# A change to a kernel

A Trainium2 kernel in raw Bass. Each change is traced through the code before it is run; then its result is given, and at the end why.

## The inputs

From the reference program:

~~~python
kernel_name = 'mk_seq_preln_d1_jaxref_r4_d73c2d'
_drawn_inputs = setup_inputs
def setup_inputs(seed: int=0):
    np.random.seed(seed)
    _w = jnp.asarray
    def _L0_attn_setup():
        import jax, jax.numpy as jnp
        import numpy as np
        D_MODEL = 256
        NUM_HEADS = 16
        B, S = (1, 1024)
        key = jax.random.key(seed)
        kx, kq, kk, kv, ko = jax.random.split(key, 5)
        std = (1.0 / D_MODEL) ** 0.5
        def trunc(k):
            return std * jax.random.truncated_normal(k, -3.0, 3.0, (D_MODEL, D_MODEL), dtype=jnp.float32)
        return {'x': jax.random.normal(kx, (B, S, D_MODEL), dtype=jnp.float32), 'W_Q': trunc(kq), 'W_K': trunc(kk), 'W_V': trunc(kv), 'W_O': trunc(ko)}
    _L0_attn_in = _L0_attn_setup()
    def _L0_ffn_setup():
        import jax, jax.numpy as jnp
        import numpy as np
        HIDDEN = 256
        MOE_FF = 128
        SHARED_FF = 704
        NUM_EXPERTS = 16
        TOP_K = 2
        NORM_TOPK = True
        key = jax.random.key(seed)
        ks = jax.random.split(key, 8)
        s = 0.02
        return {'layer_input': jax.random.normal(ks[0], (1, 512, HIDDEN), dtype=jnp.float32), 'gate_w': jax.random.normal(ks[1], (NUM_EXPERTS, HIDDEN), dtype=jnp.float32) * s, 'w_gate_up': jax.random.normal(ks[2], (NUM_EXPERTS, HIDDEN, 2 * MOE_FF), dtype=jnp.float32) * s, 'w_down': jax.random.normal(ks[3], (NUM_EXPERTS, MOE_FF, HIDDEN), dtype=jnp.float32) * s, 'shared_w_gate': jax.random.normal(ks[4], (SHARED_FF, HIDDEN), dtype=jnp.float32) * s, 'shared_w_up': jax.random.normal(ks[5], (SHARED_FF, HIDDEN), dtype=jnp.float32) * s, 'shared_w_down': jax.random.normal(ks[6], (HIDDEN, SHARED_FF), dtype=jnp.float32) * s, 'shared_gate_w': jax.random.normal(ks[7], (1, HIDDEN), dtype=jnp.float32) * s}
    _L0_ffn_in = _L0_ffn_setup()
    _d = {'L0_attn_x': _L0_attn_in['x'], 'L0_attn_W_Q': _L0_attn_in['W_Q'], 'L0_attn_W_K': _L0_attn_in['W_K'], 'L0_attn_W_V': _L0_attn_in['W_V'], 'L0_attn_W_O': _L0_attn_in['W_O'], 'L0_ffn_gate_w': _L0_ffn_in['gate_w'], 'L0_ffn_w_gate_up': _L0_ffn_in['w_gate_up'], 'L0_ffn_w_down': _L0_ffn_in['w_down'], 'L0_ffn_shared_w_gate': _L0_ffn_in['shared_w_gate'], 'L0_ffn_shared_w_up': _L0_ffn_in['shared_w_up'], 'L0_ffn_shared_w_down': _L0_ffn_in['shared_w_down'], 'L0_ffn_shared_gate_w': _L0_ffn_in['shared_gate_w']}
    _x0 = _d['L0_attn_x']
    _d['L0_attn_x'] = jax.random.normal(jax.random.fold_in(jax.random.key(seed), 1), (8, 512, 256), dtype=_x0.dtype)
    del _x0
    return _d
def setup_inputs(seed=0):
    import zlib
    import numpy as np
    out = dict(_drawn_inputs(seed))
    spreads = {}
    factors = {'L0_ffn_gate_w': 7.261,
     'L0_ffn_w_gate_up': 6.734,
     'L0_ffn_w_down': 6.73,
     'L0_ffn_shared_w_gate': 4.117,
     'L0_ffn_shared_w_up': 4.06,
     'L0_ffn_shared_w_down': 4.078,
     'L0_ffn_shared_gate_w': 8.0}
    for name, (base, spread) in spreads.items():
        noise = np.random.default_rng([zlib.crc32(name.encode()), seed]).standard_normal(out[name].shape)
        drawn = base * np.exp(spread * noise) if base else spread * noise
        out[name] = jnp.asarray(drawn.astype(out[name].dtype))
    for name, factor in factors.items():
        out[name] = (out[name] * factor).astype(out[name].dtype)
    return out
~~~

## The kernel

This version passes the check below. Parts that the changes do not touch are left out, as marked.

~~~python
import concourse.bass as bass
from concourse import mybir
from contextlib import ExitStack
P = 128
B, S, D = 8, 512, 256
H, DH = 16, 16
DK = D // P
TB = S // P
NT = B * TB
HU = 8
GH = 4
UNITS = H // HU
GROUPS = HU // GH
STRIP = P // GH
# ... lines 15 to 18 left out
SCALE = float(DH) ** -0.5
HALVES = 2
SLOTS_U = HU // HALVES
PARTS = 4
ROWS = P // HALVES
# ... lines 24 to 54 left out
def steps_of_batch(it):
    before, this, after = it >= 1, it < B, it + 1 < B
# ... lines 57 to 60 left out
    steps += phase_steps(it, 0, this, before, {(0, 1): only(before, ("oT", (old, 1))),
                                               (0, 3): only(after, ("xT", (new, 0)), ("xT", (new, 1))),
                                               (1, 0): only(after, ("Q", (new, 0))),
                                               (1, 1): only(after, ("K", (new, 0))),
                                               (1, 3): only(before, ("PV", (old, 2)))})
    steps += only(before, ("PV", (old, 3))) + only(this, ("mT", (it, 0)))
    steps += only(after, ("Q", (new, 1))) + only(before, ("oT", (old, 2)), ("oT", (old, 3))) + only(after, ("K", (new, 1)))
    steps += phase_steps(it, 1, this, this, {(0, 1): only(before, ("oTT", (old, 0)), ("oTT", (old, 1))),
                                             (0, 3): only(before, ("O", (old, 0)), ("O", (old, 1)), ("moments_x1", old)),
                                             (1, 0): only(after, ("V", (new, 0))) + only(it == B - 1, ("W", 0)),
                                             (1, 1): only(after, ("V", (new, 1))),
                                             (1, 2): only(it + 2 < B, ("moments_x", it + 2)) + only(it == B - 1, ("W", 1)),
                                             (1, 3): only(this, ("PV", (it, 0)))})
    steps += only(it == B - 1, ("W", 2), ("W", 3)) + only(it >= 2, ("R", old - 1))
    steps += only(before, ("x2T", (old, 0)), ("x2T", (old, 1))) + only(this, ("oT", (it, 0)), ("mT", (it, 1)))
    steps += only(before, ("L", (old, 0)), ("L", (old, 1)))
    steps += only(it == B, ("W", 4), ("W", 5), ("R", old))
    return steps
START_STEPS = [("moments_x", 0)] + [(kind, (0, k)) for kind, k in
                                    (("xT", 0), ("xT", 1), ("Q", 0), ("K", 0), ("Q", 1), ("K", 1), ("V", 0), ("V", 1))] + [("moments_x", 1)]
EMPTIED_BY = {"xT": "dve", "Q": "dve", "K": "dve", "max": "dve", "mT": "act", "V": "act", "oT": "dve", "oTT": "dve",
              "O": "dve", "x2T": "act", "L": "dve"}
BANKS_OF = {"S": HALVES, "PV": 1}
SPLIT_STEPS = ("xT", "Q", "K", "oTT")
class Schedule:
    def __init__(self):
        self.batches = [START_STEPS] + [steps_of_batch(it) for it in range(B + 1)]
        self.steps = [step for part in self.batches for step in part]
        self.place = {step: n for n, step in enumerate(self.steps)}
        assert len(self.place) == len(self.steps)
        self.banked = [(*step, n) for step in self.steps for n in range(BANKS_OF.get(step[0], step[0] in EMPTIED_BY))]
        self.banked_place = {step: n for n, step in enumerate(self.banked)}
# ... lines 93 to 104 left out
    def bank(self, kind, which, n=0):
        return self.banked_place[kind, which, n] % BANKS
    def freed(self, kind, which, n=0):
        if kind == "S":
            b, u, g, p = which
            return "exp", HALVES * (PAIRS * (GROUPS * (UNITS * b + u) + g) + p) + n + 1
        if kind == "PV":
            return "copy", UNITS * GROUPS * which[0] + which[1] + 1
        return EMPTIED_BY[kind], self.upto(EMPTIED_BY[kind], kind, which)
    def bank_before(self, kind, which, n=0):
        place = self.banked_place[kind, which, n] - BANKS
        return self.freed(*self.banked[place]) if place >= 0 else None
def is_number(value, *which):
    return isinstance(value, int) and value in which
class Chain:
    def __init__(self, engine, sem):
        self.engine, self.sem, self.n = engine, sem, 0
    def step(self, instruction):
        instruction.then_inc(self.sem, 1)
        self.n += 1
    def wait(self):
        self.engine.wait_ge(self.sem, self.n)
class Ticks(Chain):
# ... lines 128 to 130 left out
    def tick(self):
        if self.n:
            self.wait()
        self.step(self.tiny())
# ... lines 135 to 139 left out
def build_attention(nc, ctx, ident, stacks, projected, w_lo, x, wq, wk, wv, wo, gates, shared_up, shared_down, logits_all, top, index,
                    qk_dram, x1_dram, xn2_dram, xg_dram):
# ... lines 142 to 147 left out
    def sem(name):
        return ctx.enter_context(nc.semaphore(name))
# ... lines 150 to 159 left out
    even = stacks[:, :].rearrange("p (n s t) -> p n s t", n=2 * UNITS, s=SLOTS_U)
    qk = projected[:, :].rearrange("p (u op part t) -> p u op part t", u=UNITS, op=2, part=2)
    qk_sb = [qk[:, u] for u in range(UNITS)]
    q_st = [[even[:, 2 * u], sb(f"q_st{u}", [P, SLOTS_U, S], f32r)] for u in range(UNITS)]
    k_st = [[even[:, 2 * u + 1], sb(f"k_st{u}", [P, SLOTS_U, S], f32r)] for u in range(UNITS)]
    up_parts, down_parts, stage, xn_f, _ = ffn_views(stacks, projected, w_lo)
    chunks = []
    for src, (hi, lo) in ((shared_up, up_parts), (shared_down, down_parts)):
        width = FF if src is shared_up else EW
        for first in range(0, src.shape[1], width):
            cols = slice(first, first + width)
            chunks.append((src[:, cols], hi[:, cols], lo[:, cols]))
    assert len(chunks) == 6
    v_aug = [sb(f"v_aug{n}", [P, TB, H, STRIP], f32) for n in range(2)]
    probs = sb("probs", [P, GROUPS, PAIRS * PAIR], f32)
    wstage = probs[:, 0, 0:4 * DK * D].rearrange("p (n k d) -> p n k d", n=4, k=DK)
    const_rows = probs[0:P // PARTS, 1, 0:2 * SLOTS_U * S].rearrange("p (op n) -> p op n", op=2)
    neg_max = [sb(f"neg_max{u}", [P, TB, HU], f32) for u in range(UNITS)]
    max_row = [sb(f"max_row{u}", [HU, S], f32r) for u in range(UNITS)]
    o_raw = sb("o_raw", [P, 2, S], f32)
    inverse = sb("inverse", [P, TB, GH], f32)
    o_tok = sb("o_tok", [P, TB, D], f32)
    oT_hi, oT_lo = sb("oT_hi", [P, DK, S], f32r), sb("oT_lo", [P, DK, S], f32r)
    x1 = sb("x1", [P, TB, D], f32)
    xn2 = sb("xn2", [P, TB, D], f32)
    x2T = sb("x2T", [P, DK, S], f32)
    stats = [sb(f"stats{n}", [P, TB, 6], f32) for n in range(2)]
    mean_var = [sb(f"mean_var{n}", [P, TB, 2], f32) for n in range(2)]
    rstd = [sb(f"rstd{n}", [P, TB], f32) for n in range(2)]
    pool_scratch, dve_scratch = sb("pool_scratch", [1, 1], f32), sb("dve_scratch", [1, 1], f32)
# ... lines 190 to 195 stand in the diff
    moments_done = [sem(f"moments_done{n}") for n in range(2)]
    rstd_done, xn_done, xn2_done = sem("rstd_done"), sem("xn_done"), sem("xn2_done")
    work_ready = sem("work_ready")
    freed = {"act": sem("freed_by_act"), "dve": sem("freed_by_dve")}
# ... lines 200 to 205 stand in the diff
    emptied = {**freed, "exp": exp_done, "copy": o_copied}
    x1_out, xn2_out = sem("x1_out"), sem("xn2_out")
    shared_in, shared_hi, shared_lo = [sem("shared_in0"), sem("shared_in1")], sem("shared_hi"), sem("shared_lo")
    first_in = sem("first_in")
    dve_chain, pool_chain, dve_ticks, pool_ticks = (sem(n) for n in ("dve_chain", "pool_chain", "dve_ticks", "pool_ticks"))
    x_v = x.rearrange("b (t p) d -> b p t d", p=P)
    x1_v = x1_dram.rearrange("(b t p) d -> b p t d", b=B, p=P)
    xn2_v = xn2_dram.rearrange("(b t p) d -> b p t d", b=B, p=P)
    plan = Schedule()
    Q_PARTS, K_PARTS = (0, 0, 1), (0, 1, 0)
    WRITES_U, READS_U = 6, 2
# ... lines 217 to 223 stand in the diff
        cols = tile[:, u * P:(u + 1) * P]
        return cols.rearrange("p (h d s) -> p h d s", h=HALVES, d=DH) if n < 2 else cols
    def weight_source(n, k, u):
        cols = wstage[:, n, k, u * P:(u + 1) * P]
        return cols.rearrange("p (s h d) -> p h d s", h=HALVES, d=DH) if n < 2 else cols
# ... lines 229 to 237 stand in the diff
                for n, part in enumerate(parts):
                    sp.dma_start(rows[:, :, n, :], qk_sb[u][:, op, part].bitcast(f32)).then_inc(stack_out, 16)
        def stack_back(b, u):
            sp.wait_ge(stack_out, 16 * WRITES_U * (UNITS * b + u + 1))
            if b == 0 and u == 0:
                sp.wait_ge(const_rows_out, 32 * UNITS)
            if b >= 2:
                sp.wait_ge(scores_ready, GROUPS * PAIRS * (UNITS * (b - 2) + u + 1))
            for op, dst in enumerate((q_st[u][b % 2], k_st[u][b % 2])):
                sp.dma_start(dst[:, :, :].bitcast(f32), qk_dram[u, op]).then_inc(stack_in[u], 16)
        def max_rows(b, u):
            sp.wait_ge(freed["act"], plan.freed("mT", (b, u))[1])
            for half in range(HALVES):
                row = half * ROWS + PART_M
                sp.dma_start(q_st[u][b % 2][row:row + 1].bitcast(f32).rearrange("o s t -> o (s t)"),
                             max_row[u][half * SLOTS_U:(half + 1) * SLOTS_U, :].bitcast(f32)).then_inc(max_row_in[u], 16)
        def zero_rows(n):
            if n == 0:
                sp.wait_ge(zeros_made, 1)
            sp.dma_start(xg_dram[n * 4:(n + 1) * 4].rearrange("t p d -> p t d"), zeros[:, :].unsqueeze(1).to_broadcast([P, 4, D])).then_inc(zero_rows_out, 16)
        def shared_weights(n):
            src, hi, _ = chunks[n]
            if n == 0:
                sp.wait_ge(scores_ready, GROUPS * PAIRS * UNITS * (B - 1))
                sp.wait_ge(stack_out, 16 * WRITES_U * UNITS * B)
            if n >= 2:
                sp.wait_ge(shared_lo, n - 1)
            sp.dma_start(stage[:, n % 2, 0:src.shape[1]], src).then_inc(shared_in[n % 2], 16)
        def body(it):
            before, this, after = it >= 1, it < B, it + 1 < B
            if it + 2 < B:
                sp.wait_ge(xn_done, it + 2)
                sp.dma_start(xb[:, :, :], x_v[it + 2]).then_inc(x_in, 16)
            if before:
                if it >= 2:
                    sp.wait_ge(x1_out, 16 * (it - 1))
                    sp.wait_ge(xn2_done, it - 1)
                sp.dma_start(x1[:, :, :], x_v[it - 1]).then_inc(xres_in, 16)
            if after:
                stack_out_of_sbuf(it + 1, 0)
            if this:
                max_rows(it, 0)
            if it == B - 1:
                shared_weights(0)
                shared_weights(1)
                sp.wait_ge(xn2_out, 16)
                sp.dma_start(xn_f, xn2_v[0]).then_inc(first_in, 16)
            if after:
                stack_back(it + 1, 0)
                stack_out_of_sbuf(it + 1, 1)
                stack_back(it + 1, 1)
            if before:
                sp.wait_ge(freed["dve"], plan.freed("O", (it - 1, 1))[1])
                sp.dma_start(x1_v[it - 1], x1[:, :, :]).then_inc(x1_out, 16)
            for n in range(it * 3, min(it * 3 + 3, ZERO_DMAS)):
                zero_rows(n)
            if it == B - 1:
                shared_weights(2)
                shared_weights(3)
            if this:
                max_rows(it, 1)
            if it == B:
                shared_weights(4)
                shared_weights(5)
            if before:
                sp.wait_ge(xn2_done, it)
                sp.dma_start(xn2_v[it - 1], xn2[:, :, :]).then_inc(xn2_out, 16)
        sp.dma_start(xb[:, :, :], x_v[0]).then_inc(x_in, 16)
        for n, w in enumerate((wq, wk, wv, wo)):
            sp.dma_start(wstage[:, n], w).then_inc(weights_in[n], 16)
        sp.dma_start(gates_sb[:, :, :], gates).then_inc(gates_in, 16)
        sp.wait_ge(rows_made, 2)
        for u in range(UNITS):
            for op in range(2):
                sp.dma_start(qk_dram[u, op].rearrange("(hd n) s t -> n hd (s t)", n=PARTS)[PART_M], const_rows[:, op]).then_inc(const_rows_out, 16)
# ... lines 313 to 320 stand in the diff
        sp.wait_ge(xn2_out, 16 * B)
        sp.wait_ge(zero_rows_out, 16 * ZERO_DMAS)
        sp.wait_ge(first_in, 16)
    @block.gpsimd
    def _(pool):
        chain = Chain(pool, pool_chain)
        ticks = Ticks(pool, pool_ticks, lambda: pool.tensor_tensor(out=pool_scratch[:, 0:1], in0=minus_half[0:1, 0:1],
                                                                   in1=minus_half[0:1, 0:1], op=ALU.add))
        def layer_norm(n, source, target, apply=True):
            mv = mean_var[n]
            chain.step(pool.tensor_scalar(out=rstd[n][:, :], in0=mv[:, :, 1], scalar1=EPS, scalar2=None, op0=ALU.add))
            chain.wait()
            power = pool.tensor_tensor(out=rstd[n][:, :], in0=rstd[n][:, :], in1=minus_half[:, :], op=ALU.pow)
            if not apply:
                power.then_inc(rstd_done, 1)
                return
            chain.step(power)
            chain.wait()
            ticks.tick()
            for t in range(TB):
                out = pool.tensor_scalar(out=target[:, t, :], in0=source[:, t, :], scalar1=mv[:, t, 0:1],
                                         scalar2=rstd[n][:, t:t + 1], op0=ALU.subtract, op1=ALU.mult)
            return out
        def masks(b, group):
            G, g = b * UNITS * GROUPS + group, group % GROUPS
            for p in range(PAIRS):
# ... lines 347 to 349 left out
                for first_col, step, number in [[(0, BANK, 2)], [(0, BANK, 2), (3 * P, BANK, 2)], [(0, 2 * P, 4)]][(p >= 2) + (p >= 4)]:
                    diagonal = v.rearrange("p (k n) -> p k n", n=step)[:, :, first_col:first_col + P]
# ... lines 352 to 354 left out
        def norm_x(b):
            pool.wait_ge(moments_done[0], b + 1)
            ticks.tick()
            pool.wait_ge(work_ready, plan.upto("ready", "xT", (b - 1, 1)))
            layer_norm(0, xb, xn).then_inc(xn_done, 1)
        def norm_x1(b):
            pool.wait_ge(moments_done[1], b + 1)
            if b:
                pool.wait_ge(xn2_out, 16 * b)
                pool.wait_ge(work_ready, plan.upto("ready", "x2T", (b - 1, 1)))
            ticks.tick()
            if b < B - 1:
                layer_norm(1, x1, xn2).then_inc(xn2_done, 1)
            else:
                layer_norm(1, x1, xn2, apply=False)
        chain.step(pool.memset(minus_half[:, :], -0.5))
        chain.step(pool.memset(ident[:, :], 0.0))
        chain.step(pool.memset(ident16[:, :], 0.0))
        chain.step(pool.memset(mask16[:, :], 0.0))
        chain.wait()
        for m in (ident, ident16):
            chain.step(pool.affine_select(out=m[:, :], in_=m[:, :], compare_op=ALU.not_equal, fill=1.0, base=0,
                                          pattern=[[-1, P]], channel_multiplier=1))
        chain.step(pool.affine_select(out=mask16[:, :], in_=mask16[:, :], compare_op=ALU.is_ge, fill=NEG, base=0,
                                      pattern=[[-1, P]], channel_multiplier=1))
# ... lines 380 to 389 stand in the diff
            pool.wait_ge(shared_hi, n + 1)
            pool.tensor_tensor(out=lo, in0=stage[:, n % 2, 0:hi.shape[1]], in1=hi.bitcast(f32), op=ALU.subtract).then_inc(shared_lo, 1)
        for it in range(B + 1):
            if it + 1 < B:
                norm_x(it + 1)
            if it >= 1:
                masks(it - 1, 2)
                masks(it - 1, 3)
            if it < B:
                masks(it, 0)
            if it >= 1:
                norm_x1(it - 1)
            if it == B - 1:
                shared_lower(0)
                shared_lower(1)
            if it < B:
                masks(it, 1)
            if it == B - 1:
                shared_lower(2)
                shared_lower(3)
        shared_lower(4)
        shared_lower(5)
    @block.scalar
    def _(act):
        def split_weights(n):
            act.wait_ge(weights_in[n], 16)
            for k in range(DK):
                for u in range(UNITS):
                    act.activation(weight_view(w_hi[:, n, k], n, u), weight_source(n, k, u), ACT.Copy).then_inc(w_hi_made, 1)
        def step(kind, which):
            if kind in EMPTIED_BY and kind not in ("max", "oT", "O", "L"):
                act.wait_ge(work_ready, plan.upto("ready", kind, which))
                bank = ps_w[:, plan.bank(kind, which), :]
            if kind == "xT":
                act.activation(xT_hi[:, which[1], :], bank, ACT.Copy).then_inc(hi_done, 1)
            elif kind == "Q":
                if which[0]:
                    act.wait_ge(stack_out, 16 * WRITES_U * (UNITS * (which[0] - 1) + which[1] + 1))
# ... lines 428 to 433 stand in the diff
                b, u = which
                if b:
                    act.wait_ge(max_row_in[u], rows_ready(b - 1))
                act.activation(max_row[u][:, :], bank[0:HU, :], ACT.Copy).then_inc(freed["act"], 1)
            elif kind == "V":
                b, n = which
                act.activation(v_aug[b % 2][:, 2 * n:2 * n + 2, :, 0:DH], bank.rearrange("p (t h d) -> p t h d", t=2, h=H), ACT.Copy)\
                   .then_inc(freed["act"], 1)
            elif kind == "x2T":
                act.activation(x2T[:, which[1], :], bank, ACT.Copy).then_inc(freed["act"], 1)
            elif kind == "S":
                b, u, g, p = which
                G = GROUPS * (UNITS * b + u) + g
                if p == 0 and G >= GROUPS:
                    act.wait_ge(pv_done, G - GROUPS + 1)
                act.wait_ge(scores_ready, PAIRS * G + p + 1)
                for half in range(HALVES):
                    act.activation(probs[:, g, p * PAIR + half * BANK:p * PAIR + (half + 1) * BANK],
                                   ps_w[:, plan.bank(kind, which, half), :], ACT.Exp).then_inc(exp_done, 1)
            elif kind == "PV":
                b, group = which
                G = UNITS * GROUPS * b + group
                act.wait_ge(pv_done, G + 1)
                if G >= 2:
                    act.wait_ge(work_ready, plan.upto("ready", "oT", ((G - 2) // (UNITS * GROUPS), (G - 2) % (UNITS * GROUPS))))
                act.activation(o_raw[:, G % 2, :], ps_w[:, plan.bank(kind, which), :], ACT.Copy).then_inc(o_copied, 1)
            elif kind == "W":
                hi = chunks[which][1]
                act.wait_ge(shared_in[which % 2], 16 * (which // 2 + 1))
                act.activation(hi, stage[:, which % 2, 0:hi.shape[1]], ACT.Copy).then_inc(shared_hi, 1)
        for n in range(4):
            split_weights(n)
        for part in plan.batches:
            for kind, which in part:
                step(kind, which)
    @block.vector
    def _(dve):
        ticks = Ticks(dve, dve_ticks, lambda: dve.memset(dve_scratch[:, :], 0.0))
        chain = Chain(dve, dve_chain)
# ... lines 473 to 477 left out
        def moments(n, source):
            for t in range(TB):
                chain.step(dve.bn_stats(out=stats[n][:, t, :], in_=source[:, t, :]))
            chain.wait()
# ... lines 482 to 485 left out
        def lower(kind, which, hi_part, lo_part, scale=1.0):
            dve.wait_ge(hi_done, plan.upto("hi", kind, which))
            dve.scalar_tensor_tensor(out=lo_part, in0=ps_w[:, plan.bank(kind, which), :], scalar=scale,
                                     in1=hi_part.bitcast(f32), op0=ALU.mult, op1=ALU.subtract).then_inc(freed["dve"], 1)
        def step(kind, which):
            if kind in ("max", "oT", "O", "L"):
                dve.wait_ge(work_ready, plan.upto("ready", kind, which))
                bank = ps_w[:, plan.bank(kind, which), :]
            if kind == "xT":
                lower(kind, which, xT_hi[:, which[1], :], xT_lo[:, which[1], :])
            elif kind == "Q":
                lower(kind, which, qk_sb[which[1]][:, 0, 0, :], qk_sb[which[1]][:, 0, 1, :], SCALE)
            elif kind == "K":
                lower(kind, which, qk_sb[which[1]][:, 1, 0, :], qk_sb[which[1]][:, 1, 1, :])
            elif kind == "oTT":
                lower(kind, which, oT_hi[:, which[1], :], oT_lo[:, which[1], :])
            elif kind == "max":
                b, u, n, half = which
                qt, heads = MAX_JOBS[n]
                width, first = (qt + 1) * P, half * SLOTS_U + heads[0]
                dve.tensor_reduce(out=neg_max[u][:, qt, first:first + len(heads)],
                                  in_=bank[:, 0:len(heads) * width].rearrange("p (h n) -> p h n", h=len(heads)),
                                  axis=AX.X, op=ALU.max, negate=True).then_inc(freed["dve"], 1)
            elif kind == "oT":
                dve.wait_ge(freed["dve"], plan.before("dve", kind, which))
                v = bank.rearrange("p (t h c) -> p t h c", t=TB, h=GH)
                chain.step(dve.reciprocal(inverse[:, :, :], v[:, :, :, DH]))
                chain.wait()
                head = which[1] * GH
                dve.tensor_tensor(out=o_tok[:, :, head * DH:(head + GH) * DH].rearrange("p t (h d) -> p t h d", h=GH), in0=v[:, :, :, 0:DH],
                                  in1=inverse[:, :, :].unsqueeze(3).to_broadcast([P, TB, GH, DH]), op=ALU.mult).then_inc(freed["dve"], 1)
            elif kind == "O":
# ... lines 518 to 520 left out
                dve.tensor_tensor(out=x1[:, 2 * n:2 * n + 2, :], in0=bank.rearrange("p (t d) -> p t d", t=2),
                                  in1=x1[:, 2 * n:2 * n + 2, :], op=ALU.add).then_inc(freed["dve"], 1)
            elif kind == "moments_x":
                dve.wait_ge(x_in, 16 * (which + 1))
                moments(0, xb)
            elif kind == "moments_x1":
                dve.wait_ge(freed["dve"], plan.freed("O", (which, 1))[1])
                moments(1, x1)
                if which == B - 1:
                    dve.wait_ge(rstd_done, 2)
                    normalised(1, x1, xn2, xn2_done)
            elif kind == "L":
                b, n = which
                dve.tensor_copy(logits_all[:, b * TB + 2 * n:b * TB + 2 * n + 2, :],
                                bank[:, 0:2 * LOGITS].rearrange("p (t e) -> p t e", t=2)).then_inc(freed["dve"], 1)
            elif kind == "R":
                dve.wait_ge(freed["dve"], plan.freed("L", (which, 1))[1])
                for t in range(which * TB, (which + 1) * TB):
                    chain.step(dve.max(out=top[:, t, :], in_=logits_all[:, t, 0:E]))
                chain.wait()
                for t in range(which * TB, (which + 1) * TB):
                    chain.step(dve.max_index(out=index[:, t, :], in_max=top[:, t, :], in_values=logits_all[:, t, 0:E]))
        def split_weights(n):
            for k in range(DK):
                for u in range(UNITS):
# ... lines 546 to 551 stand in the diff
        dve.wait_ge(rstd_done, 1)
        normalised(0, xb, xn, xn_done)
        for n in range(2, 4):
            split_weights(n)
        for kind, which in START_STEPS[1:]:
            step(kind, which)
        for part in plan.batches[1:]:
            for kind, which in part:
                step(kind, which)
    @block.tensor
    def _(pe):
        def bank_for(kind, which, n=0):
            if (earlier := plan.bank_before(kind, which, n)) is not None:
                pe.wait_ge(emptied[earlier[0]], earlier[1])
            return ps_w[:, plan.bank(kind, which, n), :]
        def transposed(kind, which, source):
            out, k = bank_for(kind, which), which[1]
            for t in range(TB):
                made = pe.transpose(out[:, t * P:(t + 1) * P], source[:, t, k * P:(k + 1) * P], ident[:, :])
            made.then_inc(work_ready, 1)
        def project_qk(kind, which):
            out, n, u = bank_for(kind, which), ("Q", "K").index(kind), which[1]
            cols = slice(u * P, (u + 1) * P)
            for k in range(DK):
                made = exact_product(pe, out, (w_hi[:, n, k, cols], w_lo[:, n, k, cols]), (xT_hi[:, k, :], xT_lo[:, k, :]),
                                     start=k == 0, stop=k == DK - 1)
            made.then_inc(work_ready, 1)
        def project_tokens(kind, which, parts, n):
            out = bank_for(kind, which)
            for t in (2 * which[1], 2 * which[1] + 1):
                for k in range(DK):
                    made = exact_product(pe, out[:, (t % 2) * D:(t % 2 + 1) * D], tuple(v[:, k, t * P:(t + 1) * P] for v in parts),
                                         (w_hi[:, n, k, :], w_lo[:, n, k, :]), start=k == 0, stop=k == DK - 1)
            made.then_inc(work_ready, 1)
        def max_pair(b, u, n):
# ... lines 587 to 593 stand in the diff
                    rows = slice(half * ROWS, (half + 1) * ROWS)
                    pe.matmul(outs[half][:, i * width:(i + 1) * width], q_st[u][b % 2][rows, slot, qt * P:(qt + 1) * P],
                              k_st[u][b % 2][rows, slot, 0:width], start=i == 0, stop=False)
            for out in outs:
                blocks = out[:, 0:len(heads) * width].rearrange("p (h n) -> p h n", h=len(heads))[:, :, width - P:width]
                pe.matmul(blocks, ident16[:, :], mask16[:, :].unsqueeze(1).to_broadcast([P, len(heads), P]), start=False, stop=True)\
                  .then_inc(work_ready, 1)
        def score_pair(b, u, g, p):
            outs = [bank_for("S", (b, u, g, p), half) for half in range(HALVES)]
            if g == 0 and p == 0:
                pe.wait_ge(max_row_in[u], rows_ready(b))
            for kt in range(TB):
                for hh in range(GH):
                    pair, col, width = block_of(hh, kt)
                    if pair == p:
                        slot, half = divmod(g * GH + hh, HALVES)
                        rows = slice(half * ROWS, (half + 1) * ROWS)
                        made = pe.matmul(outs[half][:, col % BANK:col % BANK + width], k_st[u][b % 2][rows, slot, kt * P:(kt + 1) * P],
                                         q_st[u][b % 2][rows, slot, kt * P:S], start=True, stop=True)
            made.then_inc(scores_ready, 1)
        def p_v(b, group):
            G, g = UNITS * GROUPS * b + group, group % GROUPS
            out = bank_for("PV", (b, group))
            pe.wait_ge(mask_done, PAIRS * (G + 1))
            for kt in range(TB):
                for hh in range(GH):
                    pair, col, width = block_of(hh, kt)
                    made = pe.matmul(out[hh * STRIP:(hh + 1) * STRIP, kt * P:S], v_aug[b % 2][:, kt, group * GH + hh, :],
                                     probs[:, g, pair * PAIR + col:pair * PAIR + col + width], start=kt == 0, stop=kt == TB - 1)
            made.then_inc(pv_done, 1)
        def max_rows(b, u):
            out = bank_for("mT", (b, u))
            pe.wait_ge(freed["dve"], plan.freed("max", (b, u, len(MAX_JOBS) - 1, HALVES - 1))[1])
# ... lines 627 to 629 left out
        def step(kind, which):
# ... lines 631 to 634 left out
            elif kind in ("Q", "K"):
                if kind == "Q" and which[1] == 0:
                    pe.wait_ge(freed["dve"], plan.freed("xT", (which[0], 1))[1])
# ... lines 638 to 647 left out
            elif kind == "PV":
                b, group = which
                if group == 0:
                    pe.wait_ge(freed["act"], plan.freed("V", (b, 1))[1])
                p_v(b, group)
            elif kind == "oT":
                G = UNITS * GROUPS * which[0] + which[1]
# ... lines 655 to 657 left out
                    made = pe.transpose(out[:, t * P:(t + 1) * P], o_raw[:, G % 2, t * P:(t + 1) * P], ident[:, :])
                made.then_inc(work_ready, 1)
            elif kind == "oTT":
                if which[1] == 0:
                    pe.wait_ge(freed["dve"], plan.freed("oT", (which[0], 3))[1])
                transposed(kind, which, o_tok)
            elif kind == "O":
                if which[1] == 0:
                    pe.wait_ge(freed["dve"], plan.freed("oTT", (which[0], 1))[1])
                project_tokens(kind, which, (oT_hi, oT_lo), 3)
            elif kind == "x2T":
                if which[1] == 0:
                    pe.wait_ge(xn2_done, which[0] + 1)
                transposed(kind, which, xn2)
            elif kind == "L":
                if which[1] == 0:
                    pe.wait_ge(freed["act"], plan.freed("x2T", (which[0], 1))[1])
                out = bank_for(kind, which)
                for t in (2 * which[1], 2 * which[1] + 1):
                    for k in range(DK):
                        made = pe.matmul(out[:, (t % 2) * LOGITS:(t % 2 + 1) * LOGITS], x2T[:, k, t * P:(t + 1) * P], gates_sb[:, k, :],
# ... lines 679 to 684 stand in the diff
            if (kind, which) == ("V", (0, 0)):
                pe.wait_ge(w_lo_made, 4 * DK * UNITS)
            step(kind, which)
        for part in plan.batches[1:]:
            for kind, which in part:
                step(kind, which)
FF = 704
FT = (FF + P - 1) // P
FF_LAST = FF - (FT - 1) * P
F = 128
EW = DK * 2 * F + D
UP_COLS, DOWN_COLS = DK * 2 * FF, FT * D
MOE_TILES = (2 * B * S + E * (P - 1)) // P
MOE_TILES += -MOE_TILES % 4
MOE_TILES += -MOE_TILES % 8
TILE_PAIRS = MOE_TILES // 2
FOUR = 4
assert TILE_PAIRS % FOUR == 0
X_BANK, UP_BANK, H_BANK, Y_BANK = 0, 2, 4, 6
RANK_BANK, COUNT_BANK = 6, 7
RANK_READ = 4
SLOTS = MOE_TILES * P
HALF = B // 2
PER = E // HALF
assert PER % 2 == 0 and PER == TB
def ffn_views(stacks, projected, w_lo):
    up_hi, up_lo, down_hi = stacks[:, 0:UP_COLS], stacks[:, UP_COLS:2 * UP_COLS], stacks[:, 2 * UP_COLS:2 * UP_COLS + DOWN_COLS]
    down_lo = w_lo[:, 0:3].rearrange("p n k d -> p (n k d)")
    stage, rows, others = (projected[:, a:b].bitcast(mybir.dt.float32)
                           for a, b in ((0, 2 * EW), (2 * EW, 2 * EW + TB * D), (2 * EW + TB * D, 2 * EW + 2 * TB * D)))
    return ((up_hi, up_lo), (down_hi, down_lo), stage.rearrange("p (two n) -> p two n", two=2),
            rows.rearrange("p (t d) -> p t d", t=TB), others.rearrange("p (t d) -> p t d", t=TB))
def build_ffn(nc, ctx, stacks, projected, w_lo, logits_all, top, index, slots, experts_of_four, weight, gate, x1_dram, xn2_dram, xg_dram, yg_dram, y1_dram,
# ... lines 718 to 722 left out
    def sem(name):
        return ctx.enter_context(nc.semaphore(name))
    (up_hi, up_lo), (down_hi, down_lo), stage, xn, x1 = ffn_views(stacks, projected, w_lo)
    ex = sb("ex", [P, E, 2, EW], f32r)
    places, first = {}, 2 * EW + 2 * TB * D
    for name, size in (("iota_e", E), ("iota_t", MOE_TILES), ("index_f", NT * 2), ("args", 2 * NT), ("exps", 2 * NT), ("total", E),
                       ("tiles_f", E), ("tiles_to", E), ("tiles_from", E), ("base", E), ("slot_f", 2 * NT), ("expert_f", MOE_TILES)):
        places[name] = projected[:, first:first + size].bitcast(f32)
        first += size
# ... lines 732 to 773 left out
    rows = lambda d: d.rearrange("(b t p) d -> b p t d", p=P, t=TB)
    x1_v, xn2_v, y1_v = rows(x1_dram), rows(xn2_dram), rows(y1_dram)
# ... lines 776 to 792 left out
    def expert(e, part, lo, hi):
        return ex[:, e, part, lo:hi] if isinstance(e, int) else ex[:, bass.ds(e, 1), part, lo:hi].rearrange("p o n -> p (o n)")
# ... lines 795 to 798 left out
    def _(sp):
# ... lines 800 to 859 left out
        sp.wait_ge(x1_left, 16 * B)
    @block.gpsimd
    def _(pool):
# ... lines 863 to 878 left out
        for n in range(NT):
# ... lines 880 to 882 left out
            if t == 3 and 1 <= b < B - 1:
# ... lines 884 to 973 left out
    def _(dve):
        chain = Chain(dve, routing_steps)
        def do(instruction):
            chain.step(instruction)
            chain.wait()
# ... lines 979 to 981 left out
        def choices():
            do(dve.tensor_copy(index_f[:, :, :], index[:, :, 0:2]))
            dve.wait_ge(consts_done, 5)
            for c in range(2):
                chain.step(dve.tensor_tensor(out=hot[:, c], in0=iota_e[:, :].unsqueeze(1).to_broadcast([P, NT, E]),
                                             in1=index_f[:, :, c].unsqueeze(2).to_broadcast([P, NT, E]), op=ALU.is_equal))
            chain.wait()
            dve.tensor_tensor(out=both[:, :, :], in0=hot[:, 0], in1=hot[:, 1], op=ALU.add).then_inc(choices_ready, 1)
        def weights():
# ... lines 991 to 993 left out
            chain.step(dve.tensor_copy(weight[:, 0, :], args[:, 0, :]))
            chain.step(dve.tensor_tensor(out=weight[:, 1, :], in0=exps[:, 0, :], in1=args[:, 0, :], op=ALU.mult))
            chain.step(dve.tensor_copy(gate[:, :], args[:, 1, :]))
        def places_in_expert():
            dve.wait_ge(counts_ready, 1)
            chain.step(dve.tensor_copy(rank, ps[:, RANK_BANK, :].rearrange("p (t e) -> p t e", t=NT)))
            dve.tensor_copy(counts, ps[:, COUNT_BANK, :].rearrange("p (t e) -> p e t", t=NT)).then_inc(counts_left, 1)
            dve.wait_ge(counts_left, 1)
            chain.wait()
# ... lines 1003 to 1017 left out
        def chosen_slots():
            for c in range(2):
                chain.step(dve.tensor_tensor(out=hot[:, c], in0=hot[:, c], in1=slot_of, op=ALU.mult))
            chain.wait()
            for c in range(2):
                chain.step(dve.tensor_reduce(out=slot_f[:, c, :], in_=hot[:, c], axis=AX.X, op=ALU.add))
            chain.wait()
            dve.tensor_copy(slots[:, :, :], slot_f[:, :, :]).then_inc(slots_ready, 1)
        def experts_of_tiles():
            some = MOE_TILES // 2
            for first in (0, some):
                do(dve.tensor_tensor(out=passed, in0=iota_t[:, first:first + some].unsqueeze(2).to_broadcast([P, some, E]),
                                     in1=tiles_to[:, :].unsqueeze(1).to_broadcast([P, some, E]), op=ALU.is_ge))
                do(dve.tensor_reduce(out=expert_f[:, first:first + some], in_=passed, axis=AX.X, op=ALU.add))
# ... lines 1032 to 1147 left out
    def _(pe):
# ... lines 1149 to 1162 left out
        def shared(b, more):
            pe.wait_ge(xT_split, (b + 1) * DK)
            for j in range(FT):
                pe.wait_ge(h_done, b * FT + max(j - 1, 0))
                for i in range(2 if j < FT - 1 else 1):
                    col = (2 * j + i) * P
                    for k in range(DK):
                        at = slice(k * 2 * FF + col, k * 2 * FF + col + P)
# ... lines 1171 to 1204 left out
        def gate_and_up(q, n, chosen):
            pe.wait_ge(m_xT_split, q + 1)
            for i in range(2 * DK):
                t, k = divmod(i, DK)
                last = exact_product(pe, ps[:, UP_BANK + n % 2, t * 2 * F:(t + 1) * 2 * F],
                                     tuple(v[:, n % 2, i * P:(i + 1) * P] for v in (xgT_hi, xgT_lo)),
                                     tuple(expert(chosen[t], part, k * 2 * F, (k + 1) * 2 * F) for part in range(2)),
# ... lines 1212 to 1218 left out
        def project_down(q, n, chosen):
# ... lines 1220 to 1222 left out
            for t in range(2):
                last = exact_product(pe, ps[:, Y_BANK + n % 2, t * D:(t + 1) * D],
                                     tuple(v[:, n % 2, t * P:(t + 1) * P] for v in (hT_hi, hT_lo)),
                                     tuple(expert(chosen[t], part, DK * 2 * F, EW) for part in range(2)), start=True, stop=True)
# ... lines 1227 to 1263 left out
def block_program(nc, x, wq, wk, wv, wo, gates, shared_up, shared_down, experts, out):
    f32, i32 = mybir.dt.float32, mybir.dt.int32
    dram = lambda name, shape: nc.dram_tensor(name, shape, f32).ap()
    x1_dram, xn2_dram, y1_dram = (dram(n, [B * S, D]) for n in ("x1_dram", "xn2_dram", "y1_dram"))
    qk_dram = dram("qk_dram", [UNITS, 2, P, SLOTS_U, S])
    xg_dram, yg_dram = (dram(n, [MOE_TILES, P, D]) for n in ("xg_dram", "yg_dram"))
    with ExitStack() as whole:
        sb = lambda name, shape, dt: whole.enter_context(nc.sbuf_tensor(name, shape, dt))
# ... lines 1272 to 1276 left out
        stacks, projected = sb("stacks", [P, 2 * UNITS * SLOTS_U * S], mybir.dt.float32r), sb("projected", [P, UNITS * 4 * S], mybir.dt.float32r)
        w_lo = sb("w_lo", [P, 4, DK, D], mybir.dt.float32r)
        with ExitStack() as ctx:
            build_attention(nc, ctx, ident, stacks, projected, w_lo, x, wq, wk, wv, wo, gates, shared_up, shared_down, logits_all, top, index,
                            qk_dram, x1_dram, xn2_dram, xg_dram)
# ... lines 1282 to 1284 left out
def kernel(L0_attn_x, L0_attn_W_Q, L0_attn_W_K, L0_attn_W_V, L0_attn_W_O, L0_ffn_gate_w, L0_ffn_w_gate_up, L0_ffn_w_down,
# ... lines 1286 to 1306 left out
    out = nc.dram_tensor("out", (B, S, D), mybir.dt.float32, kind="ExternalOutput").ap()
# ... lines 1308 to 1310 left out
~~~

## The check

Each version is built for the chip and then run in the instruction-level simulator with its race detector on. The run must end, and the outputs must be finite and agree with the reference within bounds. A version can fail by a data race, a semaphore race, a deadlock, NaN or inf, wrong values, a read of memory that it has not written, or a refusal by the build. The simulator fills memory that was never written with NaN and refuses most reads of bytes that still belong to an earlier tile. The race detector takes semaphore waits and drains, with what follows from them, as order. Queue order serves between TensorE's matmuls and transposes, except in the row-tile case below; on another engine it does not order a compute instruction's write after an earlier compute instruction's read, whatever the distance. It also counts as data races, when nothing orders them, two engines on one PSUM bank and 32-partition quadrant, reads included; two matmuls from different row tiles of one tiling mode into one bank and quadrant; and two Pool instructions in which different Q7 cores both read or both write the same 16 partitions, the cores being counted from each operand's start partition. A wait on an engine's compute instruction covers its earlier compute instructions. Most reads of SBUF or PSUM bytes last written under another tensor's name are refused, padding included.

## Change 1, to the kernel above

~~~diff
--- before.py
+++ after.py
@@ -190,6 +190,7 @@
     ps_w = ps("ps_w", [P, BANKS, BANK])
     weights_in, gates_in = [sem(f"weights_in{n}") for n in range(4)], sem("gates_in")
     w_hi_made, w_lo_made = sem("w_hi_made"), sem("w_lo_made")
+    ones_made = sem("ones_made")
     zeros_made, rows_made, const_rows_out = sem("zeros_made"), sem("rows_made"), sem("const_rows_out")
     zero_rows_out = sem("zero_rows_out")
     x_in, xres_in = sem("x_in"), sem("xres_in")
@@ -200,6 +201,7 @@
     hi_done = sem("hi_done")
     stack_out = sem("stack_out")
     stack_in = [sem(f"stack_in{u}") for u in range(UNITS)]
+    first_in_two = [[sem(f"first_in{u}{n}") for n in range(2)] for u in range(UNITS)]
     max_row_in = [sem(f"max_row_in{u}") for u in range(UNITS)]
     scores_ready, exp_done, mask_done = sem("scores_ready"), sem("exp_done"), sem("mask_done")
     pv_done, o_copied = sem("pv_done"), sem("o_copied")
@@ -217,7 +219,7 @@
     POOL_CONSTS = 9
     ZERO_DMAS = MOE_TILES // 4
     def stacks_ready(b):
-        return 16 * READS_U * (b + 1)
+        return 16 * READS_U * b
     def rows_ready(b):
         return 16 * HALVES * (b + 1)
     def weight_view(tile, n, u):
@@ -229,9 +231,22 @@
     block = ctx.enter_context(nc.Block())
     @block.sync
     def _(sp):
+        def first_stack_out(u):
+            sp.wait_ge(freed["dve"], plan.freed("Q", (0, u))[1])
+            rows = qk_dram[u, 0].rearrange("(hd n) s t -> hd s n t", n=PARTS)
+            for n, part in enumerate(Q_PARTS):
+                sp.dma_start(rows[:, :, n, :], qk_sb[u][:, 0, part].bitcast(f32)).then_inc(stack_out, 16)
+        def first_stack_back(u):
+            sp.wait_ge(stack_out, 16 * WRITES_U * (u + 1))
+            if u == 0:
+                sp.wait_ge(const_rows_out, 32 * UNITS)
+            for first in (0, SLOTS_U // 2):
+                some = slice(first, first + SLOTS_U // 2)
+                for op, dst in enumerate((q_st[u][0], k_st[u][0])):
+                    sp.dma_start(dst[:, some, :].bitcast(f32), qk_dram[u, op][:, some, :]).then_inc(first_in_two[u][first > 0], 16)
         def stack_out_of_sbuf(b, u):
             sp.wait_ge(freed["dve"], plan.freed("K", (b, u))[1])
-            if b:
+            if b >= 2:
                 sp.wait_ge(stack_in[u], stacks_ready(b - 1))
             for op, parts in enumerate((Q_PARTS, K_PARTS)):
                 rows = qk_dram[u, op].rearrange("(hd n) s t -> hd s n t", n=PARTS)
@@ -313,8 +328,8 @@
         sp.wait_ge(xn_done, 1)
         sp.dma_start(xb[:, :, :], x_v[1]).then_inc(x_in, 16)
         for u in range(UNITS):
-            stack_out_of_sbuf(0, u)
-            stack_back(0, u)
+            first_stack_out(u)
+            first_stack_back(u)
         for it in range(B + 1):
             body(it)
         sp.wait_ge(x1_out, 16 * B)
@@ -380,10 +395,6 @@
         pool.wait_ge(moments_done[0], 1)
         ticks.tick()
         layer_norm(0, xb, xn, apply=False)
-        pool.memset(const_rows[:, 0], 0.0).then_inc(rows_made, 1)
-        pool.memset(const_rows[:, 1], 1.0).then_inc(rows_made, 1)
-        for n in range(2):
-            chain.step(pool.memset(v_aug[n][:, :, :, DH:STRIP], 1.0))
         pool.memset(zeros[:, :], 0.0).then_inc(zeros_made, 1)
         def shared_lower(n):
             _, hi, lo = chunks[n]
@@ -428,6 +439,11 @@
                 act.activation(qk_sb[which[1]][:, 0, 0, :], bank, ACT.Copy, scale=SCALE).then_inc(hi_done, 1)
             elif kind == "K":
                 act.activation(qk_sb[which[1]][:, 1, 0, :], bank, ACT.Copy).then_inc(hi_done, 1)
+                if which[0] == 0:
+                    act.wait_ge(freed["dve"], plan.freed("K", which)[1])
+                    rows = qk_dram[which[1], 1].rearrange("(hd n) s t -> hd s n t", n=PARTS)
+                    for n, part in enumerate(K_PARTS):
+                        act.dma_start(rows[:, :, n, :], qk_sb[which[1]][:, 1, part].bitcast(f32)).then_inc(stack_out, 16)
             elif kind == "oTT":
                 act.activation(oT_hi[:, which[1], :], bank, ACT.Copy).then_inc(hi_done, 1)
             elif kind == "mT":
@@ -546,6 +562,10 @@
                     dve.wait_ge(w_hi_made, (n * DK + k) * UNITS + u + 1)
                     dve.tensor_tensor(out=weight_view(w_lo[:, n, k], n, u), in0=weight_source(n, k, u),
                                       in1=weight_view(w_hi[:, n, k], n, u).bitcast(f32), op=ALU.subtract).then_inc(w_lo_made, 1)
+        dve.memset(const_rows[:, 0], 0.0).then_inc(rows_made, 1)
+        dve.memset(const_rows[:, 1], 1.0).then_inc(rows_made, 1)
+        for n in range(2):
+            dve.memset(v_aug[n][:, :, :, DH:STRIP], 1.0).then_inc(ones_made, 1)
         step("moments_x", 0)
         for n in range(2):
             split_weights(n)
@@ -587,7 +607,9 @@
             qt, heads = MAX_JOBS[n]
             width = (qt + 1) * P
             outs = [bank_for("max", (b, u, n, half)) for half in range(HALVES)]
-            if n == 0:
+            if b == 0 and n in (0, 5):
+                pe.wait_ge(first_in_two[u][n > 0], 32)
+            if b and n == 0:
                 pe.wait_ge(stack_in[u], stacks_ready(b))
             for i, slot in enumerate(heads):
                 for half in range(HALVES):
@@ -679,6 +701,7 @@
                                          start=k == 0, stop=k == DK - 1)
                 made.then_inc(work_ready, 1)
         pe.wait_ge(pool_chain, 7)
+        pe.wait_ge(ones_made, 2)
         pe.wait_ge(w_lo_made, 2 * DK * UNITS)
         pe.wait_ge(gates_in, 16)
         for kind, which in START_STEPS:
~~~

### Trace

1. Hunks in order.
 - `ones_made` is added.
 - `first_in_two[u][n]` is added, four semaphores.
 - `stacks_ready(b)` drops from 32*(b+1) to 32*b.
 - SP gains `first_stack_out` (Q parts only) and `first_stack_back` (slot halves).
 - The `stack_in` wait in `stack_out_of_sbuf` moves from b>=1 to b>=2.
 - The SP prologue calls the new functions.
 - Pool loses the `const_rows` and `v_aug` memsets, and DVE gains them at its start.
 - ACT issues the K-part DMAs for batch 0, incrementing `stack_out`.
 - PE waits on `first_in_two` for b == 0 at jobs 0 and 5, and on `ones_made` at its start.

2. Moved memsets. DVE executes `dve.memset(const_rows[:, 0], 0.0)` and the 1.0 one, each incrementing `rows_made`. SP waits for 2 before its four const DMAs. DVE waits on nothing before them, so no cycle arises. `const_rows` lies in `probs[0:32, 1, ...]` and `wstage` in `probs[:, 0, ...]`, so the weight loads do not overlap it. Does a later Exp overwrite the rows while the DMAs read them? `first_stack_back(0)` waits `const_rows_out` at 32*2 = 64 = 4*16, then issues the reads that PE awaits before its max jobs and thus before scores. That path is ordered.

3. `v_aug` ones. DVE writes columns 16:32 of both buffers, while ACT writes columns 0:16 only. PE waits `ones_made` at 2, the full count from one engine, before any p_v. The operands are fp32 in SBUF, legal for a VectorE memset.

4. Removed Pool chain steps. The old chain made 4+3 constant steps, one in the first `layer_norm`, then 2. PE's `pe.wait_ge(pool_chain, 7)` counts the first seven, which remain. `POOL_CONSTS = 9` has no printed user; any use in omitted lines cannot be judged. The ticks and the later `chain.wait()` use Python's own counter, so they stay consistent. `zeros_made` is still incremented once.

5. `first_in_two` counts. For each u, `for first in (0, SLOTS_U // 2)` gives first = 0 and 2, with two ops each, so 2*16 = 32 on each semaphore. PE waits 32 on [u][0] at n = 0 and on [u][1] at n = 5. Whether jobs 0 to 4 touch slots 0 and 1 only depends on `MAX_JOBS`, which is omitted. One split consistent with it is qt = 1, 2, 3 over slots 0 and 1, giving 1+2+2 = 5 jobs. This stays open but plausible.

6. `stacks_ready`. Batch 1 gives 32, met by the first `stack_back(1, u)` with READS_U = 2. Batch 7 gives 224, the seventh. In `stack_out_of_sbuf(2, u)` the wait is stacks_ready(1) = 32. These counts agree.

7. `stack_out` counts at the start. SP adds 3*16 = 48 for Q of u. ACT adds 3*16 = 48 for K of u. Per unit that is 96 = 16*WRITES_U, and both units give 192, so no count is short and no hang follows. The DMAs now come from two engines, so the question is which increments can fill the first 96.

8. The SP order is: wait freed Q(0,0), issue Q0 DMAs (48), then `sp.wait_ge(stack_out, 96)`. The ACT order, following START_STEPS, is: Q(0,0), K(0,0) with three DMAs, Q(0,1), K(0,1) with three DMAs, then V. Does anything hold the K(0,1) DMAs until SP has passed its wait for 96?
 - On ACT, the Q branch's `stack_out` wait is under `if which[0]:`, false for batch 0.
 - The K branch waits only `work_ready` and `act.wait_ge(freed["dve"], plan.freed("K", which)[1])`.
 - DVE's `lower` waits `hi_done`.
 - PE's `project_qk` waits on its banks and on split data. PE reaches the first stack semaphore only in `max_pair`, after all of START_STEPS.

 Nothing closes it. K0 (48) plus K1 (48) reach 96 with no Q0 part landed, and partial mixes do as well. The DMA engines page of the Trainium skill states that two in-flight DMAs sharing a semaphore can satisfy a wait before the earlier one lands, and that completion is not FIFO. In the old code `stack_out_of_sbuf(0, 1)` was issued by SP after the 96 wait, so K1 could not contribute. The wait at 96 can be met by different increments, and `first_stack_back(0)` may then read `qk_dram[0, 0]` before it is written.

9. The same ambiguity reaches ACT's own wait at Q(1,0), also 16*6*1 = 96. It protects `qk_sb[0]` against unit 0's DMAs, yet increments of ACT's K1 DMAs can stand in for those of K0. The later value 192 at u = 1 needs every batch-0 increment, since batch-1 writes follow SP's wait for 192. That one is sound.

10. The dropped `stack_in` wait. For b = 1, `stack_out_of_sbuf(1, u)` overwrites `qk_dram[u]`, which `first_stack_back(u)` reads. Its only wait is freed K(1,u). For u = 0, K(1,0) comes inside phase 0, perhaps after the max jobs of (0,0) that await both halves; `phase_steps` is omitted. For u = 1, K(1,1) is placed after phase 0 and mT(0,0), ahead of phase 1, whose following steps include mT(0,1). The max jobs of (0,1), the ones that await `first_in_two[1]`, thus seem to come later. SP itself never waits on `first_in_two`, and same-queue DMAs are unordered. A write-after-read race on `qk_dram[1]` is likely here too, much later in the program.

11. ACT DMA legality. ACT is a HWDGE issuer, and the copies are fp32 by bitcast to fp32. The K parts are complete: the hi part comes from ACT itself and is covered by DVE's `lower`, which awaits `hi_done` and frees K. Source data is therefore safe. The rows n = 0 to 2 appear disjoint from PART_M, whose value is omitted.

12. Weighing. Memset moves, new semaphore totals and operands hold. Two faults stand: the shared `stack_out` count, wrong at SP's first wait, and the likely missing order on `qk_dram[1]` in iteration 0. The first is met earlier and shows entirely in printed lines. The timing may be benign, with Q0 usually landing first, but nothing forces it. The forecast is a semaphore race on `stack_out` at 96, with a DRAM data race as the alternative report.

Verdict before the run: it fails with a semaphore race (chance of passing: 7 in 100).

### Result

The version failed with a semaphore race.

~~~text
SemaphoreRace: SP (I-70) waits for semaphore $123 stack_out >= 96, which can be met by SP (I-66) (incremented it to 16), SP (I-67) (incremented it to 32), SP (I-68) (incremented it to 48), Activation (I-1379) (incremented it to 64), Activation (I-1380) (incremented it to 80), Activation (I-1381) (incremented it to 96) and also by SP (I-68) (incremented it to 48), Activation (I-1379) (incremented it to 64), Activation (I-1380) (incremented it to 80), Activation (I-1381) (incremented it to 96), Activation (I-1387) (incremented it to 112), Activation (I-1388) (incremented it to 128): on hardware the wait may pass after either.
~~~

## Trying a fix

Step 8 found it: SP's `>= 96` for unit 0 passes on I-66 to I-68 plus Activation's I-1379 to I-1381, or with I-1387 and I-1388 of unit 1. Counts per unit also cure step 9; waits on `first_in_two` restore step 10's likely missing order.

~~~diff
--- before.py
+++ after.py
@@ -200,5 +200,5 @@
     freed = {"act": sem("freed_by_act"), "dve": sem("freed_by_dve")}
     hi_done = sem("hi_done")
-    stack_out = sem("stack_out")
+    stack_out = [sem(f"stack_out{u}") for u in range(UNITS)]
     stack_in = [sem(f"stack_in{u}") for u in range(UNITS)]
     first_in_two = [[sem(f"first_in{u}{n}") for n in range(2)] for u in range(UNITS)]
@@ -236,7 +236,7 @@
             rows = qk_dram[u, 0].rearrange("(hd n) s t -> hd s n t", n=PARTS)
             for n, part in enumerate(Q_PARTS):
-                sp.dma_start(rows[:, :, n, :], qk_sb[u][:, 0, part].bitcast(f32)).then_inc(stack_out, 16)
+                sp.dma_start(rows[:, :, n, :], qk_sb[u][:, 0, part].bitcast(f32)).then_inc(stack_out[u], 16)
         def first_stack_back(u):
-            sp.wait_ge(stack_out, 16 * WRITES_U * (u + 1))
+            sp.wait_ge(stack_out[u], 16 * WRITES_U)
             if u == 0:
                 sp.wait_ge(const_rows_out, 32 * UNITS)
@@ -249,10 +249,13 @@
             if b >= 2:
                 sp.wait_ge(stack_in[u], stacks_ready(b - 1))
+            elif b == 1:
+                for arrived in first_in_two[u]:
+                    sp.wait_ge(arrived, 32)
             for op, parts in enumerate((Q_PARTS, K_PARTS)):
                 rows = qk_dram[u, op].rearrange("(hd n) s t -> hd s n t", n=PARTS)
                 for n, part in enumerate(parts):
-                    sp.dma_start(rows[:, :, n, :], qk_sb[u][:, op, part].bitcast(f32)).then_inc(stack_out, 16)
+                    sp.dma_start(rows[:, :, n, :], qk_sb[u][:, op, part].bitcast(f32)).then_inc(stack_out[u], 16)
         def stack_back(b, u):
-            sp.wait_ge(stack_out, 16 * WRITES_U * (UNITS * b + u + 1))
+            sp.wait_ge(stack_out[u], 16 * WRITES_U * (b + 1))
             if b == 0 and u == 0:
                 sp.wait_ge(const_rows_out, 32 * UNITS)
@@ -275,5 +278,6 @@
             if n == 0:
                 sp.wait_ge(scores_ready, GROUPS * PAIRS * UNITS * (B - 1))
-                sp.wait_ge(stack_out, 16 * WRITES_U * UNITS * B)
+                for u in range(UNITS):
+                    sp.wait_ge(stack_out[u], 16 * WRITES_U * B)
             if n >= 2:
                 sp.wait_ge(shared_lo, n - 1)
@@ -436,5 +440,5 @@
             elif kind == "Q":
                 if which[0]:
-                    act.wait_ge(stack_out, 16 * WRITES_U * (UNITS * (which[0] - 1) + which[1] + 1))
+                    act.wait_ge(stack_out[which[1]], 16 * WRITES_U * which[0])
                 act.activation(qk_sb[which[1]][:, 0, 0, :], bank, ACT.Copy, scale=SCALE).then_inc(hi_done, 1)
             elif kind == "K":
@@ -444,5 +448,5 @@
                     rows = qk_dram[which[1], 1].rearrange("(hd n) s t -> hd s n t", n=PARTS)
                     for n, part in enumerate(K_PARTS):
-                        act.dma_start(rows[:, :, n, :], qk_sb[which[1]][:, 1, part].bitcast(f32)).then_inc(stack_out, 16)
+                        act.dma_start(rows[:, :, n, :], qk_sb[which[1]][:, 1, part].bitcast(f32)).then_inc(stack_out[which[1]], 16)
             elif kind == "oTT":
                 act.activation(oT_hi[:, which[1], :], bank, ACT.Copy).then_inc(hi_done, 1)
~~~

Each unit's semaphore gains 96 per batch, and SP issues batch 1's six writes of a unit only after its wait for that unit's first 96, so no other increments can fill a wait. The new `first_in_two` waits need only DMAs issued earlier, hence no cycle. One semaphore more is needed. Left open are the omitted `MAX_JOBS`, on which the split at job 5 rests, and any omitted use of `stack_out`; a pass is likely. Chance of passing: 85 in 100.

The patched version passed the check.

The pass bears out counts per unit, which cure the reported race and keep the K DMAs on ACT; the patched version was not run on a chip. The added `elif b == 1:` waits were not tested alone, and the message did not ask for them. They put back the order between batch 0's reads of `qk_dram[u]` and batch 1's writes of it that the kernel above had by its `if b:` wait on `stack_in[u]`.

## Why change 1 failed

The rule is the checker's: a wait must not be satisfiable by different sets of increments. An increment that a `>=` wait did not count is safe if ordered after the wait or after the counted increments. Before the change SP alone issued all of these DMAs, and its own wait stood between the two units. A chip could be harmed too: the Trainium skill's DMA page says that DMAs in flight on one semaphore can fill a count before an earlier one lands (harm itself not run).

The trace in hindsight. Step 8 decided it, with the 48 + 48 count at SP's wait for 96. Step 9's point about ACT's own wait is not named in the message; the patched version changes that wait too.

Step 12's "Two faults stand" is more than the run shows: step 10's suspicion about `qk_dram[1]` rested on the left-out `phase_steps`, and no message reports it. The patched version passes with a wait there, so this run does not tell whether the wait was needed. Step 10's "same-queue DMAs are unordered" is too broad: within one ring a later packet's write does come after an earlier packet's read, but nothing is ordered across engines.

Step 5's division of jobs guessed at the left-out `MAX_JOBS`. The pass fits the points that steps 4, 5 and 11 left open: `POOL_CONSTS`, the job split and `PART_M`.

To carry over. When the increments of one semaphore come to be issued from another place, list for each wait the increments that it does not count, and check that each is ordered after the wait or after the increments that the wait counts.
